# A change to a kernel

A Trainium2 kernel in raw Bass. Each change is traced through the code before it is run; then its result is given, and at the end why.

## The inputs

From the reference program:

~~~python
kernel_name = 'mk_xattn_ffn_d4_seqx_r4_c5ddf2'
~~~

The reference program's inputs, by name, type and shape:

~~~text
x: float32 [8, 256, 256]
ctx_768: float32 [8, 256, 192]
L0_xattn_Wv: float32 [128, 256]
L0_xattn_bv: float32 [128]
L0_xattn_Wt: float32 [128, 192]
L0_xattn_bt: float32 [128]
L0_ffn_shared_up: float32 [2, 128, 256]
L0_ffn_shared_down: float32 [2, 256, 128]
L0_ffn_routed_up: float32 [16, 128, 256]
L0_ffn_routed_down: float32 [16, 256, 128]
L0_ffn_router_w: float32 [16, 256]
L1_xattn_Wq: float32 [256, 1024]
L1_xattn_Wk: float32 [192, 1024]
L1_xattn_Wv: float32 [192, 1024]
L1_xattn_Wo: float32 [1024, 256]
L1_xattn_bo: float32 [256]
L1_ffn_w_gate: float32 [1024, 256]
L1_ffn_w_up: float32 [1024, 256]
L1_ffn_w_down: float32 [256, 1024]
L2_xattn_Wq: float32 [256, 512]
L2_xattn_Wk: float32 [192, 512]
L2_xattn_Wv: float32 [192, 512]
L2_xattn_Wo: float32 [512, 256]
L2_xattn_bo: float32 [256]
L2_ffn_Wv: float32 [256, 256]
L2_ffn_bv: float32 [256]
L2_ffn_Wg: float32 [8, 256]
L2_ffn_bg: float32 [8]
L2_ffn_Wp: float32 [8, 8, 256]
L2_ffn_alpha: float32 []
L2_ffn_g_r: float32 [8]
L2_ffn_b_r: float32 [8]
L2_ffn_g_c: float32 [8]
L2_ffn_b_c: float32 [8]
L2_ffn_W1: float32 [8, 32, 256]
L2_ffn_b1: float32 [8, 32]
L2_ffn_W2: float32 [8, 256, 32]
L2_ffn_b2: float32 [8, 256]
L3_xattn_W_d2v: float32 [256, 192]
L3_xattn_b_d2v: float32 [256]
L3_xattn_W_img: float32 [256, 256]
L3_xattn_b_img: float32 [256]
L3_xattn_W_txt: float32 [256, 256]
L3_xattn_b_txt: float32 [256]
L3_xattn_W_att0: float32 [128, 256]
L3_xattn_b_att0: float32 [128]
L3_xattn_W_att1: float32 [128, 256]
L3_xattn_b_att1: float32 [128]
L3_xattn_W_f1: float32 [1024, 512]
L3_xattn_b_f1: float32 [1024]
L3_xattn_W_f2: float32 [256, 1024]
L3_xattn_b_f2: float32 [256]
L3_ffn_Wr: float32 [256, 8]
L3_ffn_br: float32 [8]
L3_ffn_W1: float32 [8, 256, 1024]
L3_ffn_b1: float32 [8, 1024]
L3_ffn_W2: float32 [8, 1024, 256]
L3_ffn_b2: float32 [8, 256]
~~~

## The kernel

This version passes the check below. Parts that the changes do not touch are left out, as marked.

~~~python
import concourse.bass as bass
from concourse import mybir
from concourse.alu_op_type import AluOpType as ALU
from contextlib import ExitStack
F32 = mybir.dt.float32
BF16 = mybir.dt.bfloat16
F32R = mybir.dt.float32r
I32 = mybir.dt.int32
ACT = mybir.ActivationFunctionType
AX = mybir.AxisListType.X
ds = bass.ds
P = 128
D = 256
KD = D // P
# ... lines 15 to 17 left out
NT = T // P
CH = 512
NC = T // CH
TPC = CH // P
# ... lines 22 to 32 left out
        self.sem, self.n, self.loop = sem, 0, None
# ... lines 34 to 44 left out
    def step(self, eng, ins):
        self.mark(ins)
        self.wait(eng)
# ... lines 48 to 53 left out
        outer, K.sem = K.sem, take
        emit(K)
        K.sem = outer
# ... lines 57 to 70 left out
    K.x_in = [K.sem(f"start_x{c}") for c in range(NC)]
# ... lines 72 to 74 left out
        def _(sp):
            for c in range(NC):
                sp.dma_start(K.X[:, c * TPC:(c + 1) * TPC, :], rows[:, c * TPC:(c + 1) * TPC, :]).then_inc(K.x_in[c], 16)
        @block.vector
        def _(dve):
            dve.memset(K.zero[:], 0.0)
            dve.memset(K.blank[:], 0.0).then_inc(blank0, 1)
            dve.wait_ge(blank0, 1)
            dve.memset(K.blank[:, D:D + 1].bitcast(I32), ABSENT)
        @block.gpsimd
        def _(pool):
            pool.memset(K.ident[:], 0.0).then_inc(id0, 1)
            pool.memset(K.ones[:], 1.0)
            pool.memset(K.round[:], ROUND)
            pool.wait_ge(id0, 1)
            pool.affine_select(out=K.ident[:], in_=K.ident[:], compare_op=ALU.not_equal, fill=1.0, base=0,
                               pattern=[[-1, P]], channel_multiplier=1).then_inc(id0, 1)
            pool.wait_ge(id0, 2)
            pool.tensor_copy(K.identb[:], K.ident[:])
# ... lines 94 to 97 left out
        def _(sp):
            sp.dma_start(K.a["out"].rearrange("b (h p) d -> p (b h) d", p=P), K.X[:]).then_inc(stored, 16)
            sp.wait_ge(stored, 16)
# ... lines 101 to 104 left out
        self.K = K
        small = ctx.enter_context(K.nc.sbuf_tensor(f"{name}_small", [P, 6, NT], F32))
        self.mean2, self.dif, self.var, self.std, self.rstd, self.nmr = (small[:, i, :] for i in range(6))
        self.counted, self.coef_ok, self.std_ok = (K.sem(f"{name}_{x}") for x in ("stats", "coef", "std"))
    def vector(self, dve, have_stats):
        K, o = self.K, self.K.dve_order
# ... lines 111 to 128 left out
    def factors(self, t):
        return self.rstd[:, ds(t, 1)], self.nmr[:, ds(t, 1)]
def layernorm(K, name, load=None, keep=None, have_stats=False, maxima=None, constants=None):
    nc, X, XT, bank = K.nc, K.X, K.XT, K.bank
# ... lines 133 to 135 left out
        norm = Normaliser(K, name, ctx)
        xn = ctx.enter_context(nc.sbuf_tensor(name + "_xn", [P, U, G, D], F32))
        xn_ready, t_done, t_read, kept = (K.sem(f"{name}_{x}") for x in ("xn", "tdone", "tread", "kept"))
# ... lines 139 to 145 left out
                def _(sp):
                    load(sp)
            if constants:
                @block.gpsimd
                def _(pool):
                    constants(pool)
            if keep is not None:
                @block.gpsimd
                def _(pool):
                    def body(g, u):
                        pool.wait_ge(xn_ready, G * (g + 1))
                        pool.tensor_copy(keep[:, ds(g * G, G), :], xn[:, u, :, :]).then_inc(kept, 1)
                    groups(pool, body)
# ... lines 159 to 195 left out
            def _(pe):
                def body(g, u):
                    pe.wait_ge(xn_ready, G * (g + 1))
                    pe.wait_ge(t_read, KD * g)
                    for k in range(KD):
                        for j in range(G):
                            last = pe.transpose(bank[u * KD + k][:, j * P:(j + 1) * P], xn[:, u, j, k * P:(k + 1) * P], K.ident[:])
                        last.then_inc(t_done, 1)
                groups(pe, body)
# ... lines 205 to 213 left out
        self.K, self.first, self.last, self.raw = K, first, last, raw
# ... lines 215 to 217 left out
        self.loaded = {i: K.sem(f"{name}_loaded{i}") for i in range(first, last)}
# ... lines 219 to 223 left out
        lo, hi = piece * self.PIECE, (piece + 1) * self.PIECE
# ... lines 225 to 229 left out
        return sum(len(self.parts(p)) for p in range(pieces))
# ... lines 231 to 245 left out
        lo, hi = self.span(i)
        act.activation(self.q[:, lo:hi], self.raw[:, lo:hi], ACT.Abs, accum_out=sums[:, i:i + 1]).then_inc(summed, 1)
    def low(self, pool, piece):
        for i, lo, hi in self.parts(piece):
# ... lines 250 to 252 left out
        for i, lo, hi in self.parts(piece):
# ... lines 254 to 260 left out
    def step(self, pool, n):
        piece = n // 3
        if n % 3 == 0:
            self.low(pool, piece)
        elif n % 3 == 1:
            self.compare_high(pool, piece)
        else:
            self.combine(pool, piece)
# ... lines 269 to 276 left out
    nc, a, X, XT, CT, bank, ternary = K.nc, K.a, K.X, K.XT, K.CT, K.bank, K.ternary
# ... lines 278 to 280 left out
        def sb(n, shape, dt=F32):
            return ctx.enter_context(nc.sbuf_tensor("l0x_" + n, shape, dt))
        wv, wt, bv, bt = sb("wv", [P, KD, HV]), sb("wt", [P, 2, HV]), sb("bv", [P, 1]), sb("bt", [P, 1])
        vT, tT, sq = sb("vT", [P, 2, CH]), sb("tT", [P, 2, CH]), sb("sq", [P, 2, 2, CH])
        norm, rn = sb("norm", [P, 2, 2 * TPC]), sb("rn", [P, 2, 2 * TPC])
# ... lines 286 to 288 left out
        loaded = K.sem("l0x_loaded")
        xn, small, share = sb("xn", [P, 2, TPC, D]), sb("small", [P, 6, NT]), sb("share", [P, NW])
        mean2, dif, var, std, rstd, nmr = (small[:, n, :] for n in range(6))
        HALF = NT // 2
        var_ok, std_ok, xn_ok, t_done, t_read, share_ok = (K.sem("l0x_" + n) for n in ("var", "std", "xn", "tdone", "tread", "share"))
# ... lines 294 to 297 left out
            def _(sp):
                load_rows(sp, wv, a["L0_xattn_WvT"], loaded)
                load_rows(sp, wt, a["L0_xattn_WtT"], loaded)
                sp.dma_start(bv[:], a["L0_xattn_bv"].rearrange("(p a) -> p a", a=1)).then_inc(loaded, 16)
                sp.dma_start(bt[:], a["L0_xattn_bt"].rearrange("(p a) -> p a", a=1)).then_inc(loaded, 16)
                load_rows(sp, CT, a["ctxT"], K.ctx_loaded)
                sp.dma_start(CT[HALF_C:P, 1, :], a["ctxT"][P:DC, :]).then_inc(K.ctx_loaded, 16)
                ternary.load(sp)
                back.load(sp)
            @block.gpsimd
            def _(pool):
                for i, (_, rows, cols) in enumerate(TERNARY):
                    last = pool.memset(share[:, i:i + 1], 1.0 / (rows * cols))
                last.then_inc(share_ok, 1)
# ... lines 312 to 442 left out
                def factors(h):
                    w = slice(h * HALF, (h + 1) * HALF)
                    dve.wait_ge(std_ok, h + 1)
                    o.step(dve, dve.reciprocal(rstd[:, w], std[:, w]))
                    o.step(dve, dve.scalar_tensor_tensor(nmr[:, w], mean2[:, w], -0.5, rstd[:, w], ALU.mult, ALU.mult))
                def normalise(c):
                    if c >= 2:
                        dve.wait_ge(t_done, KD * (c - 1))
                    for j in range(TPC):
                        t = c * TPC + j
                        dve.tensor_scalar(xn[:, c % 2, j, :], X[:, t, :], rstd[:, t:t + 1], nmr[:, t:t + 1], ALU.mult, ALU.add).then_inc(xn_ok, 1)
# ... lines 454 to 512 left out
    nc, a, X, XT, bank, ternary = K.nc, K.a, K.X, K.XT, K.bank, K.ternary
    NS, ER, TOP = 2, 16, 4
    E = NS + ER
# ... lines 516 to 519 left out
        def sb(n, shape, dt=F32):
            return ctx.enter_context(nc.sbuf_tensor("l0f_" + n, shape, dt))
        wr, gates = sb("wr", [P, KD, ER]), sb("gates", [P, NT, E])
        XH, XL = sb("xh", [P, KD, T], F32R), sb("xl", [P, KD, T], F32R)
        xn = sb("xn", [P, 2, TPC, D])
        lg, vals, top, rep = sb("lg", [P, NT, ER]), sb("vals", [P, NT, W]), sb("top", [P, NT, 8]), sb("rep", [P, NT, W])
        ex, mask, mx, sm = sb("ex", [P, NT, ER]), sb("mask", [P, NT, ER]), sb("mx", [P, NT, 1]), sb("sm", [P, NT, 1])
        wu, wd = [sb(f"wu{s}", [P, D]) for s in range(2)], [sb(f"wd{s}", [P, D]) for s in range(2)]
        wu_r = [[sb(f"wu{part}{s}", [P, D], F32R) for part in ("hi", "lo")] for s in range(2)]
        wd_r = [[sb(f"wd{part}{s}", [P, D], F32R) for part in ("hi", "lo")] for s in range(2)]
        h, h_hi, h_lo = sb("h", [P, 2, CH]), sb("hhi", [P, 2, CH], F32R), sb("hlo", [P, 2, CH], F32R)
        norm = Normaliser(K, "l0f_ln", ctx)
        back = TernaryWeights(K, ctx, "l0f_back", FRONT_TERNARY, len(TERNARY), K.raw[:, 0:6144])
        xn_ok, t_done, t_read, x_hi, x_lo, logits, sh, xp, ones_ok, wr_in = (
            K.sem("l0f_" + n) for n in ("xn", "tdone", "tread", "xhi", "xlo", "logits", "shifted", "exp", "ones", "wrin"))
        up_done, gelu_done, hi_done, lo_done, y_done, added, w_hi, w_ok = (
            K.sem("l0f_" + n) for n in ("updone", "gelu", "hi", "lo", "ydone", "added", "whi", "wok"))
        loaded = [K.sem(f"l0f_loaded{s}") for s in range(2)]
# ... lines 538 to 688 left out
                def normalise(c):
                    if c >= 2:
                        dve.wait_ge(t_done, KD * (c - 1))
                    for j in range(TPC):
                        rstd, nmr = norm.factors(c * TPC + j)
                        dve.tensor_scalar(xn[:, c % 2, j, :], X[:, c * TPC + j, :], rstd, nmr, ALU.mult, ALU.add).then_inc(xn_ok, 1)
                def rest(n):
                    c = n % NC
                    dve.wait_ge(hi_done, n + 1)
                    if n >= 2:
                        dve.wait_ge(y_done, n - 1)
                    dve.tensor_tensor(h_lo[:, c % 2, :], h[:, c % 2, :], h_hi[:, c % 2, :].bitcast(F32), ALU.subtract).then_inc(lo_done, 1)
# ... lines 701 to 749 left out
def load_attention_weights(K, eng, name, free=None):
    long, H = ATTENTION[name]
    n = 0
    for i, (w, part) in enumerate(zip(attention_raw(K, H), ("Wq", "Wk", "Wv", "Wo"))):
# ... lines 754 to 761 left out
    K.raw_needed[name] = K.raw_count
# ... lines 763 to 765 left out
    LOADED = 16 * 5
    def __init__(self, K, ctx):
        def sb(n, shape, dt=F32):
            return ctx.enter_context(K.nc.sbuf_tensor("view_" + n, shape, dt))
        self.K = K
        self.x = K.raw[:, 4096:8192].rearrange("p (k t) -> p k t", k=KD)
        self.q, self.lift = sb("q", [P, KD, T], BF16), sb("lift", [P, 2, KD, CH])
        self.weights, self.bias = sb("w", [P, TERNARY_AT[8] - TERNARY_AT[3]], BF16), sb("bias", [P, 6])
        self.staged = [sb(f"staged{i}", [P, CH]) for i in range(2)]
        self.item, self.part, self.wide, self.s, self.inv = sb("item", [P, 3]), sb("part", [P, 2, 2 * NC]), sb("wide", [P, 3]), sb("s", [P, 3]), sb("inv", [P, 3])
        self.row, self.top, self.scale = sb("row", [1, 3, P]), sb("top", [1, 3]), sb("scale", [P, 4])
        self.loaded, self.item_ok, self.top_ok, self.s_ok, self.inv_ok, self.scale_ok, self.lifted, self.quantised, self.part_ok = (
            K.sem("view_" + n) for n in ("loaded", "item", "top", "s", "inv", "scale", "lifted", "quantised", "part"))
# ... lines 779 to 785 left out
        for n, lo, hi in (("d2v", 0, 2), ("img", 2, 4), ("att0", 4, 5), ("att1", 5, 6)):
# ... lines 787 to 789 left out
        cols = TERNARY[i][2]
# ... lines 791 to 797 left out
        lo, hi, w = ((0, 1, 3), (1, 2, 4), (2, 4, 6))[g]
        dve.tensor_scalar(self.scale[:, lo:hi], self.K.wscale[:, w:w + hi - lo], self.s[:, one], None, ALU.mult).then_inc(self.scale_ok, 1)
def cross_attention(K, name, have_stats, ctx_max=None, following=None, vision=None):
    nc, a, X, CT, bank = K.nc, K.a, K.X, K.CT, K.bank
# ... lines 802 to 809 left out
    with ExitStack() as ctx:
        def sb(n, shape, dt=F32):
            return ctx.enter_context(nc.sbuf_tensor(f"{name}_{n}", shape, dt))
        wq, wk, wv, wo = ([sb(n + part, [P, kt, cols], F32R) for part in ("hi", "lo")]
                          for n, kt, cols in (("wq", KD, HD), ("wk", 2, HD), ("wv", 2, HD), ("wo", HP, D)))
        raw_q, raw_k, raw_v, raw_o = attention_raw(K, H)
        bo = sb("bo", [P, D])
        norm = Normaliser(K, name, ctx)
# ... lines 818 to 820 left out
        xn = [flat[:, 3072 + s * 512:3584 + s * 512].rearrange("p (t d) -> p t d", t=QT) for s in range(2)]
        xhi, xlo = ([sb(f"{n}{s}", [P, KD, S], F32R) for s in range(2)] for n in ("xhi", "xlo"))
# ... lines 823 to 828 left out
        w_hi, wqk_lo, wv_lo, wo_lo, w_zero, bo_ok, split_done = (
            K.sem(f"{name}_{x}") for x in ("whi", "wqklo", "wvlo", "wolo", "wzero", "bo", "split"))
        xn_ok, xlo_ok, c_hi, c_ok, unit_done, unit_read = (
            K.sem(f"{name}_{x}") for x in ("xn", "xlo", "chi", "c", "unitdone", "unitread"))
        s_done = [K.sem(f"{name}_sdone{i}") for i in range(2)]
        pv_done = [K.sem(f"{name}_pvdone{i}") for i in range(2)]
        max_done, exp_done, rs_ok, norm_ok, t_done, pt_ok = (
            K.sem(f"{name}_{x}") for x in ("maxdone", "expdone", "rs", "normed", "tdone", "pt"))
        o_hi, o_lo, y_done, x_bo, x_added = (K.sem(f"{name}_{x}") for x in ("ohi", "olo", "ydone", "xbo", "xadded"))
# ... lines 838 to 858 left out
        before = {}
# ... lines 860 to 865 left out
        with nc.Block() as block:
# ... lines 867 to 1006 left out
            def _(act):
# ... lines 1008 to 1012 left out
                def copy(u):
# ... lines 1014 to 1027 left out
                    elif kind == "w":
# ... lines 1029 to 1035 left out
                        elif g == 1:
                            for b in range(2):
                                last = act.activation(view.x[:, half, c * CH + b * S:c * CH + (b + 1) * S], place[u][:, b * S:(b + 1) * S], ACT.Identity,
                                                      bias=view.bias[:, 2 + half:3 + half], scale=view.scale[:, 1:2], accum_out=K.avg[:, half, 2 * c + b:2 * c + b + 1])
# ... lines 1040 to 1091 left out
            def _(dve):
# ... lines 1093 to 1095 left out
                def normalise(b):
                    if b >= 2:
                        dve.wait_ge(unit_done, number["x", b - 2] + 1)
                    for j in range(QT):
                        rstd, nmr = norm.factors(b * QT + j)
                        dve.tensor_scalar(xn[b % 2][:, j, :], X[:, b * QT + j, :], rstd, nmr, ALU.mult, ALU.add).then_inc(xn_ok, 1)
                def low_x(b):
                    dve.wait_ge(unit_read, number["x", b] + 1)
                    dve.tensor_tensor(xlo[b % 2][:], place["x", b][:].rearrange("p (a s) -> p a s", a=2), xhi[b % 2][:].bitcast(F32),
                                      ALU.subtract).then_inc(xlo_ok, 1)
# ... lines 1106 to 1196 left out
            def _(pool):
# ... lines 1198 to 1215 left out
                def bias(b):
# ... lines 1217 to 1260 left out
def l1_ffn(K):
    nc, a, X, bank = K.nc, K.a, K.X, K.bank
    N, G = 1024, TPC
    KN = N // P
    with ExitStack() as ctx:
        def sb(n, shape, dt=F32):
            return ctx.enter_context(nc.sbuf_tensor("l1f_" + n, shape, dt))
        q = sb("q", [P, TERNARY_AT[3]], BF16)
        qg, qu, qd = (q[:, TERNARY_AT[i]:TERNARY_AT[i + 1]].rearrange("p (k n) -> p k n", n=TERNARY[i][2]) for i in range(3))
        norm = Normaliser(K, "l1f_ln", ctx)
        xn, xq, XQ = sb("xn", [P, 2, G, D]), sb("xq", [P, 2, G, D]), sb("xq_t", [P, KD, T], BF16)
        inv, scl, sg, su = sb("inv", [P, NT]), sb("scl", [P, NT]), sb("sg", [P, NT]), sb("su", [P, NT])
        g, h, hq, hT = sb("g", [P, 2, N]), sb("h", [P, 2, N]), sb("hq", [P, 2, N]), sb("hT", [P, 2, KN, P], BF16)
        amax, hscl, down = sb("amax", [P, NT]), sb("hscl", [P, NT]), sb("down", [P, NT])
        minus = sb("minus", [P, 1])
        loaded, const, xn_ok, x_max, x_scl, xq_ok, x_turned, xT_ok, factors = (
            K.sem("l1f_" + n) for n in ("loaded", "const", "xn", "xmax", "xscl", "xq", "xturned", "xt", "factors"))
        gate_done, up_done, gate_ok, h_ok, hscl_ok, lifted, turned, hT_ok, y_done, added, down_ok = (
            K.sem("l1f_" + n) for n in ("gate", "up", "gateok", "hok", "hscl", "lifted", "turned", "htok", "ydone", "added", "down"))
        gb, ub, tb, yb, xb = bank[0:2], bank[2:4], bank[4:6], bank[6], bank[7]
        with nc.Block() as block:
            @block.sync
            def _(sp):
                sp.dma_start(q[:], K.qweights[:, 0:TERNARY_AT[3]]).then_inc(loaded, 16)
                sp.wait_ge(loaded, 16)
            @block.gpsimd
            def _(pool):
                def normalise(c):
                    if c >= 2:
                        pool.wait_ge(xq_ok, G * (c - 1))
                        pool.wait_ge(x_max, c - 1)
                    for j in range(G):
                        rstd, nmr = norm.factors(c * G + j)
                        pool.tensor_scalar(xn[:, c % 2, j, :], X[:, c * G + j, :], rstd, nmr, ALU.mult, ALU.add).then_inc(xn_ok, 1)
# ... lines 1295 to 1367 left out
            def _(act):
# ... lines 1369 to 1372 left out
                def silu(t, half):
# ... lines 1374 to 1378 left out
                def lift_hidden(t):
# ... lines 1380 to 1382 left out
                    act.activation(hq[:, t % 2, :], h[:, t % 2, :], ACT.Identity, bias=K.round[:], scale=hscl[:, t:t + 1]).then_inc(lifted, 1)
                def copy_turned(t):
                    if t >= 2:
                        act.wait_ge(y_done, t - 1)
                    for half in range(2):
                        act.wait_ge(turned, 2 * t + half + 1)
                        act.activation(hT[:, t % 2, half * TPC:(half + 1) * TPC, :].rearrange("p i n -> p (i n)"), tb[half][:],
                                       ACT.Identity, bias=minus[:]).then_inc(hT_ok, 1)
# ... lines 1391 to 1408 left out
            def _(dve):
                o = K.dve_order
                def row_scales(c):
                    w = slice(c * G, (c + 1) * G)
                    dve.wait_ge(xn_ok, G * (c + 1))
                    dve.tensor_reduce(inv[:, w], xn[:, c % 2, :, :], AX, ALU.max, apply_absolute_value=True).then_inc(x_max, 1)
# ... lines 1415 to 1417 left out
                    dve.tensor_scalar(sg[:, w], inv[:, w], K.wscale[:, 0:1], None, ALU.mult).then_inc(factors, 1)
                    dve.tensor_scalar(su[:, w], inv[:, w], K.wscale[:, 1:2], None, ALU.mult).then_inc(factors, 1)
                def hidden(t):
                    dve.wait_ge(up_done, t + 1)
                    dve.wait_ge(factors, 2 * (t // G + 1))
                    if t >= 2:
                        dve.wait_ge(lifted, t - 1)
                    for half in range(2):
                        w = slice(half * CH, (half + 1) * CH)
                        dve.wait_ge(gate_ok, 2 * t + half + 1)
                        dve.scalar_tensor_tensor(h[:, t % 2, w], ub[half][:], su[:, t:t + 1], g[:, t % 2, w], ALU.mult, ALU.mult).then_inc(h_ok, 1)
                    if t >= 2:
                        add_output(t - 2)
                    dve.wait_ge(h_ok, 2 * (t + 1))
# ... lines 1432 to 1436 left out
                def add_output(t):
                    dve.wait_ge(y_done, t + 1)
                    dve.wait_ge(down_ok, t + 1)
                    dve.scalar_tensor_tensor(X[:, t, :], yb[:, 0:D], down[:, t:t + 1], X[:, t, :], ALU.mult, ALU.add).then_inc(added, 1)
# ... lines 1441 to 1460 left out
def l2_ffn(K):
    nc, a, X, XT, bank = K.nc, K.a, K.X, K.XT, K.bank
    E, INNER, PROJ, TOP = 8, 32, 8, 2
    NH = E * INNER
    N1 = E + NH + E * PROJ
    W = E + 8 - TOP
    HALVES = 2
    TH, CPH = NT // HALVES, NC // HALVES
    with ExitStack() as ctx:
        def sb(n, shape, dt=F32):
# ... lines 1471 to 1489 stand in the diff
            def _(sp):
                n = load_rows(sp, wv, a["L2_ffn_WvT"], loaded) + load_rows(sp, w1, a["L2_ffn_W1cat"], loaded)
                n += load_rows(sp, w2, a["L2_ffn_W2cat"], loaded)
                small = [(bv[:], a["L2_ffn_bv"]), (b1[:, 0:E + NH], a["L2_ffn_b1cat"].partition_broadcast(P)), (b2[:], a["L2_ffn_b2"]),
                         (alpha[:], a["L2_ffn_alpha"].partition_broadcast(P)),
                         (gb[:].rearrange("p a b e -> p (a b e)"), a["L2_ffn_gb"].partition_broadcast(P))]
                for dst, src in small:
                    sp.dma_start(dst, src).then_inc(loaded, 16)
                assert n + 16 * len(small) == LOADED
# ... lines 1499 to 1534 stand in the diff
                        for j in range(TPC):
                            last = pe.transpose(bank[6 + k][:, j * P:(j + 1) * P], hid[:, c * TPC + j, k * P:(k + 1) * P], K.ident[:])
# ... lines 1537 to 1562 stand in the diff
                    if c + 1 < NC:
                        turn_hidden(c + 1)
                    outputs(c, 1)
# ... lines 1566 to 1578 stand in the diff
                def root_var(h):
                    act.wait_ge(var_ok, h + 1)
                    act.activation(var[:], var[:], ACT.Sqrt).then_inc(std_ok, 1)
                def exp_silu(h):
                    act.wait_ge(sh, h + 1)
                    act.activation(ex[:], ex[:], ACT.Exp).then_inc(xp, 1)
                    w = slice(h * TH, (h + 1) * TH)
                    act.activation(hid[:, w, :], r[:, w, E:E + NH], ACT.Silu).then_inc(silu, 1)
                def copy_turned(c):
# ... lines 1588 to 1596 stand in the diff
                act.wait_ge(loaded, LOADED)
                copy_v(0)
                copy_x(2)
                copy_v(1)
                copy_x(3)
                act.activation(alpha[:], alpha[:], ACT.Sigmoid).then_inc(sg, 1)
                root_css(0)
                root_var(0)
                copy_v(2)
                exp_silu(0)
                copy_v(3)
                root_css(1)
                copy_turned(0)
                root_var(1)
# ... lines 1611 to 1616 stand in the diff
                bc, b8 = [P, 2, TH, E], [P, 2 * TH, E]
                zf, zcf = z[:].rearrange("p a t e -> p (a t) e"), zc[:].rearrange("p a t e -> p (a t) e")
                def normalise(c):
                    if c >= 2:
                        dve.wait_ge(t_done, KD * (c - 1))
# ... lines 1622 to 1627 stand in the diff
                        dve.wait_ge(s_done, t + 1)
                        dve.tensor_tensor(r[:, t, :], bank[2 + t % 2][:, 0:N1], b1[:], ALU.add).then_inc(r_ok, 1)
                def choose(h):
                    w = slice(h * TH, (h + 1) * TH)
                    dve.wait_ge(r_ok, TH * (h + 1))
                    pv = r[:, w, E + NH:N1]
                    o.step(dve, dve.tensor_tensor(pv2[:], pv, pv, ALU.mult))
# ... lines 1635 to 1639 left out
                    o.step(dve, dve.tensor_tensor(zcf, zf, mean[:].unsqueeze(2).to_broadcast(b8), ALU.subtract))
# ... lines 1641 to 1645 left out
                    o.step(dve, dve.tensor_tensor(zcf, zcf, var[:].unsqueeze(2).to_broadcast(b8), ALU.mult))
                    o.step(dve, dve.tensor_tensor(zc[:], zc[:], gb[:, 0, :, :].unsqueeze(2).to_broadcast(bc), ALU.mult))
                    o.step(dve, dve.tensor_tensor(zc[:], zc[:], gb[:, 1, :, :].unsqueeze(2).to_broadcast(bc), ALU.add))
                    dve.wait_ge(sg, 1)
                    o.step(dve, dve.scalar_tensor_tensor(vals[:, :, 0:E], zc[:, 1, :, :], alpha[:], zc[:, 0, :, :], ALU.mult, ALU.add))
                    select_top(K, dve, o, vals, top, rep, mask[:], E, TOP)
                    dve.tensor_tensor(ex[:], vals[:, :, 0:E], top[:, :, 0:1].to_broadcast([P, TH, E]), ALU.subtract).then_inc(sh, 1)
                def weigh(h):
                    w = slice(h * TH, (h + 1) * TH)
                    dve.wait_ge(xp, h + 1)
# ... lines 1656 to 1665 stand in the diff
                        xt = X[:, c * TPC + j, :]
                        dve.tensor_tensor(xt, xt, bank[4 + j // 2][:, (j % 2) * D:(j % 2 + 1) * D], ALU.add).then_inc(added, 1)
                    for j in range(TPC):
                        dve.wait_ge(added, TPC * c + j + 1)
                        token_stats(K, dve, c * TPC + j)
                o.mark(dve.memset(vals[:, :, E:W], NEG))
                o.mark(dve.memset(b1[:, E + NH:N1], 0.0))
                norm.vector(dve, K.first < 5)
# ... lines 1674 to 1692 stand in the diff
    n_p = sum(len(parts) for parts, _ in items)
    work = [(x, q, i) for i, (parts, _) in enumerate(items) for x, q in parts]
    with ExitStack() as ctx:
        def sb(n, shape, dt=F32):
            return ctx.enter_context(nc.sbuf_tensor(f"{name}_{n}", shape, dt))
        part_max, item_max = sb("pmax", [P, n_p]) if maxima is None else maxima, sb("imax", [P, n_i])
        top, inv = sb("top", [n_i, 1]), sb("inv", [P, n_i]) if inverse is None else inverse
        maxed, turned, topped, spread, inv_ok, scaled = (K.sem(f"{name}_{x}") for x in ("maxed", "turned", "topped", "spread", "inv", "scaled"))
        with nc.Block() as block:
            @block.vector
            def _(dve):
                o = K.dve_order
                if maxima is None:
                    o.step(dve, dve.memset(part_max[:], 0.0))
                    n = 0
                    for parts, _ in items:
                        for x, q in parts:
# ... lines 1710 to 1713 left out
                for i, (parts, _) in enumerate(items):
# ... lines 1715 to 1734 left out
            def _(pe):
                pe.wait_ge(maxed, n_i)
                pe.transpose(K.bank[0][0:n_i, 0:P], item_max[:], K.ident[:]).then_inc(turned, 1)
                pe.wait_ge(topped, 1)
                pe.matmul(K.bank[1][:, 0:n_i], top[:].to_broadcast([n_i, P]), K.ident[0:n_i, 0:n_i], start=True, stop=True).then_inc(spread, 1)
            @block.scalar
            def _(act):
                act.wait_ge(inv_ok, n_i)
                for x, q, i in work[:-1]:
                    p = x.shape[0]
                    act.activation(x, x, ACT.Identity, bias=K.round[0:p, :], scale=inv[0:p, i:i + 1]).then_inc(scaled, 1)
def bit_linear(K, name, jobs, relu=False, maxima=None):
# ... lines 1747 to 1750 left out
    with ExitStack() as ctx:
        scale = ctx.enter_context(nc.sbuf_tensor(name + "_scale", [P, len(jobs)], F32))
        scale_ok, done, read = K.sem(name + "_scale"), K.sem(name + "_done"), K.sem(name + "_read")
        with nc.Block() as block:
# ... lines 1755 to 1777 left out
            def _(act):
                act.sem_inc(read, R)
                act.wait_ge(scale_ok, len(jobs))
                with act.Fori(0, NC) as c:
                    for u, (j, m) in enumerate(units):
                        out, bias = jobs[j][3], jobs[j][6]
                        act.wait_ge(done, c * len(units) + u + 1)
                        act.activation(out[:, m, ds(c * CH, CH)], K.bank[u % R][:], ACT.Relu if relu else ACT.Identity,
                                       bias=bias[:, m:m + 1], scale=scale[:, j:j + 1]).then_inc(read, 1)
def shared_key_attention(K, name, F, kv, area, avg, maxima):
    nc, bank = K.nc, K.bank
    QT, A = S // P, kv.shape[1]
    R, L = 4, 3
    N = A * B
    sc, tp, yb, kb_t = bank[0:3], bank[3:5], bank[5:7], bank[7]
    with ExitStack() as ctx:
        def sb(n, shape, dt=F32):
            return ctx.enter_context(nc.sbuf_tensor(f"{name}_{n}", shape, dt))
# ... lines 1796 to 1800 left out
        kb_ok, fs_ok, s_done, k_done, kt_ok, max_ok, exp_ok, rs_ok, pr_ok, t_done, pt_ok, y_done, added = (
            K.sem(f"{name}_{x}") for x in ("kb", "fs", "sdone", "kdone", "kt", "max", "exp", "rs", "pr", "tdone", "pt", "ydone", "added"))
        with nc.Block() as block:
            @block.gpsimd
            def _(pool):
                for n in range(N):
                    i, b = divmod(n, B)
                    if n >= 2:
                        pool.wait_ge(k_done, n - 1)
                    pool.tensor_copy(kb[:, n % 2, :], kv[:, i, b * S:(b + 1) * S]).then_inc(kb_ok, 1)
# ... lines 1811 to 1850 left out
            def _(act):
# ... lines 1852 to 1858 left out
                def normalise(n):
                    act.wait_ge(rs_ok, n + 1)
                    for q in range(QT):
                        last = act.activation(pr[:, n % R, q, :], pr[:, n % R, q, :], ACT.Identity, scale=rs[:, n % R, q:q + 1])
                    last.then_inc(pr_ok, 1)
# ... lines 1864 to 1876 left out
            def _(dve):
# ... lines 1878 to 1892 left out
                def factors(n):
                    dve.wait_ge(exp_ok, QT * (n + 1))
                    if n >= R:
                        dve.wait_ge(pr_ok, n - R + 1)
                    o.step(dve, dve.reciprocal(rs[:, n % R, :], sums[:, n % R, :]))
                    dve.tensor_scalar(rs[:, n % R, :], rs[:, n % R, :], 0.1, None, ALU.mult).then_inc(rs_ok, 1)
# ... lines 1899 to 1936 left out
    step = 15
    K.slots_blank_n = 16 * -(-tiles // step)
# ... lines 1939 to 1942 left out
def place_and_route(K, hid, qh, qf2, inv, scale2, bias2, colsum, rows, xT, wr, br, wu, const, out_tables):
    nc, a, X, bank = K.nc, K.a, K.X, K.bank
# ... lines 1945 to 1948 left out
    with ExitStack() as ctx:
        def sb(n, shape, dt=F32):
            return ctx.enter_context(nc.sbuf_tensor("l3t_" + n, shape, dt))
# ... lines 1952 to 1961 left out
        mean2, dif, var, std, rstd, nmr = (coef[:, i, :] for i in range(6))
        q_ok, y_done, x_ok, shift_ok, lifted = (K.sem("l3t_" + n) for n in ("q", "ydone", "x", "shift", "lifted"))
        var_ok, std_ok, coef_ok, xn_ok, t_done, xT_ok = (K.sem("l3t_" + n) for n in ("var", "std", "coef", "xn", "tdone", "xt"))
# ... lines 1965 to 1967 left out
        with nc.Block() as block:
# ... lines 1969 to 1984 left out
            def _(act):
# ... lines 1986 to 1994 left out
                def normalise(c):
                    act.wait_ge(coef_ok, c + 1)
                    for j in range(TPC):
                        t = c * TPC + j
                        act.activation(row[t][:, 0:D], X[:, t, :], ACT.Identity, bias=nmr[:, j:j + 1], scale=rstd[:, j:j + 1]).then_inc(xn_ok, 1)
# ... lines 2000 to 2066 left out
            def _(dve):
# ... lines 2068 to 2091 left out
                def factors(c):
                    dve.wait_ge(std_ok, c + 1)
                    o.step(dve, dve.reciprocal(rstd, std))
                    dve.scalar_tensor_tensor(nmr, mean2, -0.5, rstd, ALU.mult, ALU.mult).then_inc(coef_ok, 1)
# ... lines 2096 to 2165 left out
def routed_tiles(K, name, E, N, wu, wd, b1, b2_src, tile_expert, tile_row, weights, weights_n, chosen):
    nc, bank = K.nc, K.bank
    HT, U, V = N // P, 6, 3
# ... lines 2169 to 2171 left out
    def part(area, at, n, k):
# ... lines 2173 to 2175 left out
    b2, hT = part(1, 0, D, E), [part(1, E * D + u * N, P, HT) for u in range(2)]
    x_in = [K.sem(f"{name}_xin{u}") for u in range(U)]
    acc_in, y_out = ([K.sem(f"{name}_{n}{u}") for u in range(V)] for n in ("accin", "yout"))
    b2_in, x_turned, xT_ok, up_done, w_act, w_dve, hT_act, hT_dve, y_done, y_biased, y_ok, nmax_ok, exp_ok = (
# ... lines 2180 to 2183 left out
    with ExitStack() as ctx:
        def sb(n, shape):
            return ctx.enter_context(nc.sbuf_tensor(f"{name}_{n}", shape, F32))
        nmax, sums, gate, ex = sb("nmax", [P, V]), sb("sums", [P, V]), sb("gate", [P, V]), sb("ex", [P, V, E])
# ... lines 2188 to 2326 left out
def l3_both(K):
    nc, a, X, XT, CT, bank = K.nc, K.a, K.X, K.XT, K.CT, K.bank
    N = 1024
    KN = N // P
    E = EXPERTS3
    with ExitStack() as ctx:
        def sb(n, shape, dt=F32, c=ctx):
            return c.enter_context(nc.sbuf_tensor("l3x_" + n, shape, dt))
# ... lines 2335 to 2414 left out
            def _(act):
                act.wait_ge(scale_ok, 1)
                for u, (c, m) in enumerate(units):
                    act.wait_ge(done, u + 1)
                    act.activation(hid[:, c, m, :], bank[u % 4][:], ACT.Relu, bias=bias["f1"][:, m:m + 1], scale=scale[:]).then_inc(read, 1)
            @block.vector
            def _(dve):
                dve.tensor_tensor(scale[:], s[:, 4:5], wsc["f1"], ALU.mult).then_inc(scale_ok, 1)
                dve.wait_ge(summed, 1)
                dve.tensor_scalar(colsum[:], bank[7][:, 0:D], Q_LIFT, None, ALU.mult)
                for u, (c, m) in enumerate(units):
                    dve.wait_ge(read, u + 1)
                    dve.tensor_reduce(hid_max[:, u:u + 1], hid[:, c, m, :], AX, ALU.max, apply_absolute_value=True)
            @block.gpsimd
            def _(pool):
                for t in range(NT):
                    pool.tensor_copy(slot_row(K, t)[:, D:D + 1].bitcast(I32), token[:, t:t + 1])
# ... lines 2432 to 2434 left out
            def _(dve):
                K.dve_order.step(dve, dve.tensor_tensor(out_scale[:, 0:1], s[:, 5:6], wsc["f2"], ALU.mult))
                dve.tensor_scalar(out_scale[:, 1:2], out_scale[:, 0:1], -1.0, None, ALU.mult)
# ... lines 2438 to 2455 left out
        def sb(n, shape, dt=F32):
            return ctx.enter_context(nc.sbuf_tensor(n, shape, dt))
# ... lines 2458 to 2478 left out
                def _(sp):
                    sp.wait_ge(K.ctx_loaded, 48)
# ... lines 2481 to 2538 left out
~~~

## The check

Each version is built for the chip and then run in the instruction-level simulator with its race detector on. The run must end, and the outputs must be finite and agree with the reference within bounds. A version can fail by a data race, a semaphore race, a deadlock, NaN or inf, wrong values, a read of memory that it has not written, or a refusal by the build. The simulator fills memory that was never written with NaN and refuses most reads of bytes that still belong to an earlier tile. The race detector takes semaphore waits and drains, with what follows from them, as order. Queue order serves between TensorE's matmuls and transposes, except in the row-tile case below; on another engine it does not order a compute instruction's write after an earlier compute instruction's read, whatever the distance. It also counts as data races, when nothing orders them, two engines on one PSUM bank and 32-partition quadrant, reads included; two matmuls from different row tiles of one tiling mode into one bank and quadrant; and two Pool instructions in which different Q7 cores both read or both write the same 16 partitions, the cores being counted from each operand's start partition. A wait on an engine's compute instruction covers its earlier compute instructions. Most reads of SBUF or PSUM bytes last written under another tensor's name are refused, padding included.

## Change 1, to the kernel above

~~~diff
--- before.py
+++ after.py
@@ -1471,19 +1471,27 @@
             return ctx.enter_context(nc.sbuf_tensor("l2f_" + n, shape, dt))
         wv, w1, w2 = sb("wv", [P, KD, D]), sb("w1", [P, KD, N1]), sb("w2", [P, KD, D])
         bv, b1, b2 = sb("bv", [P, KD]), sb("b1", [P, N1]), sb("b2", [E, D])
+        wv_r, w1_r, w2_r = ([sb(n + part, [P, KD, cols], F32R) for part in ("hi", "lo")] for n, cols in (("wv", D), ("w1", N1), ("w2", D)))
+        b2_r, ident_r = [sb("b2" + part, [E, D], F32R) for part in ("hi", "lo")], sb("ident_r", [P, P], F32R)
+        xh, xl = (sb(n, [P, 2, KD, CH], F32R) for n in ("xh", "xl"))
         gb, alpha = sb("gb", [P, 2, 2, E]), sb("alpha", [P, 1])
-        xn, vT, r = sb("xn", [P, 2, TPC, D]), sb("vT", [P, NC, KD, CH]), sb("r", [P, NT, N1])
+        xn, r = sb("xn", [P, 2, TPC, D]), sb("r", [P, NT, N1])
+        vT = [sb("vT" + part, [P, NC, KD, CH], F32R) for part in ("hi", "lo")]
         pv2, css = sb("pv2", [P, TH, E * PROJ]), sb("css", [P, TH * E])
         z, zc, mean, var = sb("z", [P, 2, TH, E]), sb("zc", [P, 2, TH, E]), sb("mean", [P, 2 * TH]), sb("var", [P, 2 * TH])
         vals, top, rep = sb("vals", [P, TH, W]), sb("top", [P, TH, 8]), sb("rep", [P, TH, W])
         mask, ex, sm, we = sb("mask", [P, TH, E]), sb("ex", [P, TH, E]), sb("sm", [P, TH, 1]), sb("we", [P, NT, E])
-        hid, hT, weT = sb("hid", [P, NT, NH]), sb("hT", [P, 2, 2, CH]), sb("weT", [E, 2, CH])
+        hid = sb("hid", [P, NT, NH])
+        hT = [sb("hT" + part, [P, 2, 2, CH], F32R) for part in ("hi", "lo")]
+        weT = [sb("weT" + part, [E, 2, CH], F32R) for part in ("hi", "lo")]
         norm = Normaliser(K, "l2f_ln", ctx)
         loaded = K.sem("l2f_loaded")
         xn_ready, t_done, t_read = (K.sem("l2f_" + n) for n in ("xn", "tdone", "tread"))
         names = ("vdone", "vok", "sdone", "rok", "css", "cok", "var", "std", "sh", "xp", "silu", "hok", "turned", "tok", "ydone", "added", "sig")
         v_done, v_ok, s_done, r_ok, css_ok, c_ok, var_ok, std_ok, sh, xp, silu, h_ok, turned, t_ok, y_done, added, sg = (
             K.sem("l2f_" + n) for n in names)
+        we_ok = K.sem("l2f_weok")
+        w_hi, w_ok, x_lo, v_lo, t_lo = (K.sem("l2f_" + n) for n in ("whi", "wok", "xlo", "vlo", "tlo"))
         LOADED = 16 * 8
         with nc.Block() as block:
             @block.sync
@@ -1499,36 +1507,46 @@
                 sp.wait_ge(loaded, LOADED)
             @block.tensor
             def _(pe):
+                def thirds(w, hi, lo):
+                    return [(w[part], x, k) for part, x in ((0, hi), (1, hi), (0, lo)) for k in range(KD)]
                 def turn_rows(c):
                     pe.wait_ge(xn_ready, TPC * (c + 1))
                     if c >= 2:
                         pe.wait_ge(t_read, KD * (c - 1))
+                        pe.wait_ge(x_lo, KD * (c - 1))
                     for k in range(KD):
                         for j in range(TPC):
                             last = pe.transpose(bank[4 + c % 2 * KD + k][:, j * P:(j + 1) * P], xn[:, c % 2, j, k * P:(k + 1) * P], K.ident[:])
                         last.then_inc(t_done, 1)
                 def first_products(c):
                     pe.wait_ge(t_read, KD * (c + 1))
+                    pe.wait_ge(x_lo, KD * (c + 1))
                     if c:
                         pe.wait_ge(v_ok, KD * c)
+                        pe.wait_ge(v_lo, KD * c)
                     for m in range(KD):
-                        for k in range(KD):
-                            last = pe.matmul(bank[m][:], wv[:, k, m * P:(m + 1) * P], XT[:, k, c * CH:(c + 1) * CH], start=k == 0, stop=k == KD - 1)
+                        for i, (w, x, k) in enumerate(thirds(wv_r, xh, xl)):
+                            last = pe.matmul(bank[m][:], w[:, k, m * P:(m + 1) * P], x[:, c % 2, k, :], start=i == 0, stop=i == 3 * KD - 1)
                         last.then_inc(v_done, 1)
+                def second_products(c):
                     pe.wait_ge(v_ok, KD * (c + 1))
+                    pe.wait_ge(v_lo, KD * (c + 1))
                     for j in range(TPC):
                         t = c * TPC + j
                         if t >= 2:
                             pe.wait_ge(r_ok, t - 1)
-                        for k in range(KD):
-                            last = pe.matmul(bank[2 + t % 2][:, 0:N1], vT[:, c, k, j * P:(j + 1) * P], w1[:, k, :], start=k == 0, stop=k == KD - 1)
+                        for i, (w, x, k) in enumerate(thirds(w1_r, *vT)):
+                            last = pe.matmul(bank[2 + t % 2][:, 0:N1], x[:, c, k, j * P:(j + 1) * P], w[:, k, :], start=i == 0, stop=i == 3 * KD - 1)
                         last.then_inc(s_done, 1)
                 def turn_hidden(c):
                     pe.wait_ge(h_ok, c // CPH + 1)
                     pe.wait_ge(v_ok, KD * NC)
+                    pe.wait_ge(v_lo, KD * NC)
                     pe.wait_ge(t_read, KD * NC)
+                    pe.wait_ge(x_lo, KD * NC)
                     if c:
                         pe.wait_ge(t_ok, 3 * c)
+                        pe.wait_ge(t_lo, 3 * c)
                     for j in range(TPC):
                         pe.transpose(bank[0][0:E, j * P:(j + 1) * P], we[:, c * TPC + j, :], K.ident[:])
                     for k in range(2):
@@ -1537,26 +1555,35 @@
                     last.then_inc(turned, 1)
                 def outputs(c, half):
                     pe.wait_ge(t_ok, 3 * (c + 1))
+                    pe.wait_ge(t_lo, 3 * (c + 1))
                     if c:
                         pe.wait_ge(added, TPC * (c - 1) + 2 * half + 2)
                     for j in (2 * half, 2 * half + 1):
                         w = slice(j * P, (j + 1) * P)
                         y = bank[4 + half][:, (j % 2) * D:(j % 2 + 1) * D]
-                        pe.matmul(y, weT[:, c % 2, w], b2[:], start=True, stop=False)
-                        for k in range(2):
-                            pe.matmul(y, hT[:, c % 2, k, w], w2[:, k, :], start=False, stop=False)
+                        for i, (part, x) in enumerate(((0, weT[0]), (1, weT[0]), (0, weT[1]))):
+                            pe.matmul(y, x[:, c % 2, w], b2_r[part][:], start=i == 0, stop=False)
+                        for part, x, k in thirds(w2_r, *hT):
+                            pe.matmul(y, x[:, c % 2, k, w], part[:, k, :], start=False, stop=False)
                         for k in range(KD):
-                            last = pe.matmul(y[:, k * P:(k + 1) * P], vT[:, c, k, w], K.ident[:], start=False, stop=k == KD - 1)
+                            for x in vT:
+                                last = pe.matmul(y[:, k * P:(k + 1) * P], x[:, c, k, w], ident_r[:], start=False, stop=k == KD - 1 and x is vT[1])
                     last.then_inc(y_done, 1)
                 turn_rows(0)
                 turn_rows(1)
-                pe.wait_ge(loaded, LOADED)
+                pe.wait_ge(w_ok, 1)
                 first_products(0)
                 turn_rows(2)
                 first_products(1)
+                pe.wait_ge(w_ok, 2)
+                second_products(0)
                 turn_rows(3)
                 first_products(2)
+                second_products(1)
                 first_products(3)
+                second_products(2)
+                second_products(3)
+                pe.wait_ge(w_ok, 5)
                 turn_hidden(0)
                 for c in range(NC):
                     outputs(c, 0)
@@ -1566,13 +1593,15 @@
             @block.scalar
             def _(act):
                 def copy_x(c):
+                    if c >= 2:
+                        act.wait_ge(v_done, KD * (c - 1))
                     for k in range(KD):
                         act.wait_ge(t_done, KD * c + k + 1)
-                        act.activation(XT[:, k, c * CH:(c + 1) * CH], bank[4 + c % 2 * KD + k][:], ACT.Copy).then_inc(t_read, 1)
+                        act.activation(xh[:, c % 2, k, :], bank[4 + c % 2 * KD + k][:], ACT.Copy).then_inc(t_read, 1)
                 def copy_v(c):
                     for m in range(KD):
                         act.wait_ge(v_done, KD * c + m + 1)
-                        act.activation(vT[:, c, m, :], bank[m][:], ACT.Identity, bias=bv[:, m:m + 1]).then_inc(v_ok, 1)
+                        act.activation(vT[0][:, c, m, :], bank[m][:], ACT.Identity, bias=bv[:, m:m + 1]).then_inc(v_ok, 1)
                 def root_css(h):
                     act.wait_ge(css_ok, h + 1)
                     act.activation(z[:, 1, :, :].rearrange("p t e -> p (t e)"), css[:], ACT.Sqrt, scale=1.0 / PROJ).then_inc(c_ok, 1)
@@ -1588,9 +1617,9 @@
                     act.wait_ge(turned, c + 1)
                     if c >= 2:
                         act.wait_ge(y_done, 2 * (c - 1))
-                    act.activation(weT[:, c % 2, :], bank[0][0:E, :], ACT.Copy).then_inc(t_ok, 1)
+                    act.activation(weT[0][:, c % 2, :], bank[0][0:E, :], ACT.Copy).then_inc(t_ok, 1)
                     for k in range(2):
-                        act.activation(hT[:, c % 2, k, :], bank[6 + k][:], ACT.Copy).then_inc(t_ok, 1)
+                        act.activation(hT[0][:, c % 2, k, :], bank[6 + k][:], ACT.Copy).then_inc(t_ok, 1)
                 norm.scalar(act)
                 copy_x(0)
                 copy_x(1)
@@ -1611,6 +1640,43 @@
                 exp_silu(1)
                 for c in range(1, NC):
                     copy_turned(c)
+            @block.gpsimd
+            def _(pool):
+                def split(w, parts):
+                    for k in range(KD):
+                        pool.tensor_scalar(parts[0][:, k, :], w[:, k, :], 1.0, None, ALU.mult).then_inc(w_hi, 1)
+                def rest(w, parts, n):
+                    pool.wait_ge(w_hi, n)
+                    for k in range(KD):
+                        last = pool.tensor_tensor(parts[1][:, k, :], w[:, k, :], parts[0][:, k, :].bitcast(F32), ALU.subtract)
+                    last.then_inc(w_ok, 1)
+                def normalise(c):
+                    pool.wait_ge(t_done, KD * (c - 1))
+                    for j in range(TPC):
+                        rstd, nmr = norm.factors(c * TPC + j)
+                        pool.tensor_scalar(xn[:, c % 2, j, :], X[:, c * TPC + j, :], rstd, nmr, ALU.mult, ALU.add).then_inc(xn_ready, 1)
+                def weigh(h):
+                    pool.wait_ge(silu, h + 1)
+                    pool.wait_ge(we_ok, h + 1)
+                    w = slice(h * TH, (h + 1) * TH)
+                    hv = hid[:, w, :].rearrange("p t (e i) -> p (t e) i", i=INNER)
+                    pool.tensor_tensor(hv, hv, we[:, w, :].rearrange("p t e -> p (t e)").unsqueeze(2).to_broadcast([P, TH * E, INNER]), ALU.mult).then_inc(h_ok, 1)
+                pool.wait_ge(norm.coef_ok, 2)
+                pool.wait_ge(loaded, LOADED)
+                split(wv, wv_r)
+                split(w1, w1_r)
+                rest(wv, wv_r, 2)
+                rest(w1, w1_r, 4)
+                normalise(2)
+                normalise(3)
+                split(w2, w2_r)
+                pool.tensor_scalar(b2_r[0][:], b2[:], 1.0, None, ALU.mult).then_inc(w_hi, 1)
+                pool.tensor_scalar(ident_r[:], K.ident[:], 1.0, None, ALU.mult).then_inc(w_ok, 1)
+                rest(w2, w2_r, 6)
+                pool.wait_ge(w_hi, 7)
+                pool.tensor_tensor(b2_r[1][:], b2[:], b2_r[0][:].bitcast(F32), ALU.subtract).then_inc(w_ok, 1)
+                weigh(0)
+                weigh(1)
             @block.vector
             def _(dve):
                 o = K.dve_order
@@ -1622,6 +1688,25 @@
                     for j in range(TPC):
                         rstd, nmr = norm.factors(c * TPC + j)
                         dve.tensor_scalar(xn[:, c % 2, j, :], X[:, c * TPC + j, :], rstd, nmr, ALU.mult, ALU.add).then_inc(xn_ready, 1)
+                def low_x(c):
+                    if c >= 2:
+                        dve.wait_ge(v_done, KD * (c - 1))
+                    for k in range(KD):
+                        dve.wait_ge(t_read, KD * c + k + 1)
+                        dve.tensor_tensor(xl[:, c % 2, k, :], bank[4 + c % 2 * KD + k][:], xh[:, c % 2, k, :].bitcast(F32), ALU.subtract).then_inc(x_lo, 1)
+                def low_v(c):
+                    for m in range(KD):
+                        dve.wait_ge(v_ok, KD * c + m + 1)
+                        dve.scalar_tensor_tensor(vT[1][:, c, m, :], bank[m][:], bv[:, m:m + 1], vT[0][:, c, m, :].bitcast(F32),
+                                                 ALU.add, ALU.subtract).then_inc(v_lo, 1)
+                def low_turned(c):
+                    if c >= 2:
+                        dve.wait_ge(y_done, 2 * (c - 1))
+                    dve.wait_ge(t_ok, 3 * c + 1)
+                    dve.tensor_tensor(weT[1][:, c % 2, :], bank[0][0:E, :], weT[0][:, c % 2, :].bitcast(F32), ALU.subtract).then_inc(t_lo, 1)
+                    for k in range(2):
+                        dve.wait_ge(t_ok, 3 * c + k + 2)
+                        dve.tensor_tensor(hT[1][:, c % 2, k, :], bank[6 + k][:], hT[0][:, c % 2, k, :].bitcast(F32), ALU.subtract).then_inc(t_lo, 1)
                 def add_bias(c):
                     for j in range(TPC):
                         t = c * TPC + j
@@ -1656,10 +1741,7 @@
                     o.step(dve, dve.tensor_tensor(ex[:], ex[:], mask[:], ALU.mult))
                     o.step(dve, dve.tensor_reduce(sm[:], ex[:], AX, ALU.add))
                     o.step(dve, dve.reciprocal(sm[:], sm[:]))
-                    o.step(dve, dve.tensor_tensor(we[:, w, :], ex[:], sm[:].to_broadcast([P, TH, E]), ALU.mult))
-                    dve.wait_ge(silu, h + 1)
-                    hv = hid[:, w, :].rearrange("p t (e i) -> p (t e) i", i=INNER)
-                    dve.tensor_tensor(hv, hv, we[:, w, :].rearrange("p t e -> p (t e)").unsqueeze(2).to_broadcast([P, TH * E, INNER]), ALU.mult).then_inc(h_ok, 1)
+                    dve.tensor_tensor(we[:, w, :], ex[:], sm[:].to_broadcast([P, TH, E]), ALU.mult).then_inc(we_ok, 1)
                 def add_outputs(c):
                     for j in range(TPC):
                         dve.wait_ge(y_done, 2 * c + j // 2 + 1)
@@ -1674,19 +1756,29 @@
                 dve.wait_ge(norm.coef_ok, 2)
                 normalise(0)
                 normalise(1)
-                normalise(2)
+                low_x(0)
+                low_x(1)
                 dve.wait_ge(loaded, LOADED)
+                low_v(0)
+                low_x(2)
+                low_v(1)
                 add_bias(0)
-                normalise(3)
+                low_x(3)
+                low_v(2)
                 add_bias(1)
+                low_v(3)
                 choose(0)
                 add_bias(2)
                 weigh(0)
                 add_bias(3)
                 choose(1)
+                low_turned(0)
                 weigh(1)
+                low_turned(1)
                 for c in range(NC):
                     add_outputs(c)
+                    if c + 2 < NC:
+                        low_turned(c + 2)
 def global_quant(K, name, items, maxima=None, inverse=None):
     nc = K.nc
     n_i = len(items)
~~~

### Trace

1. Hunks, in order.
 - Allocations: F32R hi/lo pairs for `wv`, `w1`, `w2`, `b2`, `vT`, `hT`, `weT`; `ident_r`; `xh`/`xl` with two slots; semaphores `we_ok`, `w_hi`, `w_ok`, `x_lo`, `v_lo`, `t_lo`.
 - TensorE: three-term products, `second_products` split out, new waits on `x_lo`, `v_lo`, `t_lo`, `w_ok`.
 - ScalarE: `copy_x`, `copy_v`, `copy_turned` write the high parts. Its call list at lines 1597 to 1610 stands outside the hunks (offset 29 before and after).
 - Pool: new block with `split`, `rest`, `normalise(2)`, `normalise(3)`, `weigh`.
 - VectorE: `low_x`, `low_v`, `low_turned`; `weigh` shortened; new call order.

2. Sizes. `copy_x(3)` and `copy_v(3)` give NC = 4, so T = 2048 and NT = 16; KD = 2, TPC = 4, TH = 8, N1 = 8 + 256 + 64 = 328. The additions come to weights 15488 + ident 512 + xh/xl 16384 + vT 16384 + hT 8192 + weT 4096 = 61056 bytes minus nothing shared. Rechecking the weights: 4096 + 5248 + 4096 + 2048 = 15488, so the sum holds at 61056. That is large growth, but which outer tensors (`K.raw`, `CT`, the vision tensors) live here is left out, so no total can be formed.

3. Operands. `thirds(wv_r, xh, xl)` yields (weight, x, k) six times, start at i = 0 and stop at i = 5. `outputs` starts with `weT[0]` and `b2_r[0]`, adds hT and then vT with `ident_r`; every matmul has both sides F32R. The output is at most 512 fp32 columns, one bank. Pool touches only SBUF, as the Trainium skill's PSUM page demands. `low_x` and `low_v` each have one PSUM tensor input, which that page allows. Nothing illegal here.

4. Weight order on Pool. `split(wv)` makes `w_hi` 2, `split(w1)` 4; `rest(wv, wv_r, 2)` and `rest(w1, w1_r, 4)` wait for just that. `w_ok` becomes 1, 2, then 3 with `ident_r`, 4 with w2, 5 with b2. TensorE waits for 1, 2 and 5, each before the first use of those bytes.

5. Banks. Can VectorE meet ScalarE or TensorE in banks 4 to 7? `low_x` waits `t_read` KD * c + k + 1, after ScalarE's read of that same bank, and `turn_rows(2)` waits `x_lo` 2. Banks 0 and 1: `low_v` follows `v_ok`, and `first_products(c)` waits `v_lo` KD * c. Turned banks: `turn_hidden(c)` waits `t_lo` 3 * c. These pairs are ordered.

6. `xn_ready` now has two incrementing engines. VectorE gives 1 to 4 in `normalise(0)` and 5 to 8 in `normalise(1)`; Pool's `normalise(2)` starts after `pool.wait_ge(t_done, KD * (c - 1))`, that is t_done 2, which follows `turn_rows(0)` and hence only xn_ready 4. Does anything place Pool's four increments after VectorE's `normalise(1)`? Pool's other waits are `coef_ok`, `loaded` and its own `w_hi`; none does. TensorE's wait for 8 in `turn_rows(1)` could be met partly by Pool. In practice Pool does eight weight passes first, so timing favours VectorE, but no wait enforces it. This is a possible semaphore race, left open for ranking.

7. `weigh`. The last product's `o.step` and the `silu` wait went away; Pool waits `silu` and `we_ok` itself. `ex` is read by the last VectorE op of `weigh(0)` and rewritten at the end of `choose(1)`, after many `o.step` waits on later VectorE instructions, which cover it. `sm` is likewise rewritten in `weigh(1)` behind those. That closes.

8. Progress, first trips. VectorE: `low_x(0)`, `low_x(1)` need ScalarE's `copy_x(0)`, `copy_x(1)`: present. `low_v(0)` waits `v_ok` 1 and 2 from `copy_v(0)`, fed by `first_products(0)` after `w_ok` 1. `low_x(2)` waits `t_read` 5 and 6, from `copy_x(2)`, fed by `turn_rows(2)` after Pool's `normalise(2)`. `low_v(1)` takes `v_ok` 3 and 4 from `copy_v(1)`. `add_bias(0)` takes `s_done` 1 to 4 from `second_products(0)`, which only needs `w_ok` 2 and chunk 0. `low_x(3)` takes `t_read` 7 and 8 from `copy_x(3)`. All move.

9. Next on VectorE is `low_v(2)`: `dve.wait_ge(v_ok, KD * c + m + 1)` with c = 2, m = 0 asks for 5. Only `copy_v` increments `v_ok`; `copy_v(0)` and `copy_v(1)` brought it to 4, so `copy_v(2)` must run. Where does ScalarE stand? Its unchanged list reads `copy_x(3)`, the Sigmoid, `root_css(0)`, `root_var(0)`, `copy_v(2)`. So `root_css(0)` comes first, with `act.wait_ge(css_ok, h + 1)`, needing css_ok 1.

10. Who brings `css_ok` to 1? The increment itself is left out, but `css` is built from `pv2`, which `choose(0)` computes after `dve.wait_ge(r_ok, TH * (h + 1))`, r_ok 8. That takes t = 4 to 7 from `add_bias(1)`. VectorE's new list is `low_x(3)`, `low_v(2)`, `add_bias(1)`, `low_v(3)`, `choose(0)`. Both `add_bias(1)` and `choose(0)` stand behind the blocked `low_v(2)`.

11. The cycle: VectorE in `low_v(2)` waits for `copy_v(2)`; ScalarE in `root_css(0)` waits for `choose(0)`; `choose(0)` is behind `low_v(2)` on VectorE's queue. Each queue is in program order, so timing cannot undo it. Before the change VectorE reached `choose(0)` without any `v_ok` wait, so the ScalarE order was harmless; `low_v(3)` before `choose(0)` adds a second knot through `exp_silu(0)`, which needs `sh` from `choose(0)`. TensorE stalls too, in `second_products(1)` at t = 6, where it waits r_ok 5.

12. Weighing. The wait cycle on `v_ok` and `css_ok` is met on every schedule and stops the run. The two-engine `xn_ready` is a fault that depends on timing or on how the detector treats it, and ranks second; space cannot be summed. The forecast is a hang in `l2_ffn`, with VectorE at `low_v(2)` and ScalarE at `root_css(0)`.

Verdict before the run: it deadlocks (chance of passing: 3 in 100).

### Result

The version failed with a semaphore race.

~~~text
SemaphoreRace: Pool (I-14647) increments semaphore 130:l2f_xn from 8 to 9 and is not ordered after PE (I-14043)'s wait for it >= 8, which can be met by DVE (I-14692) (incremented it to 5), DVE (I-14693) (incremented it to 6), DVE (I-14694) (incremented it to 7), DVE (I-14695) (incremented it to 8) and also by DVE (I-14692) (incremented it to 5), DVE (I-14693) (incremented it to 6), DVE (I-14694) (incremented it to 7) and this update: on hardware the wait may pass after either.
~~~

## Trying a fix

Step 6 found it: Pool's `normalise(2)` makes increment 9 of `l2f_xn`, which PE's wait for 8 could count instead of DVE's eighth. Pool needs `t_done` 4, which follows that wait. Steps 9 to 11 hold too: `copy_v(2)` and `copy_v(3)` must precede `root_css(0)`.

~~~diff
--- before.py
+++ after.py
@@ -1629,10 +1629,10 @@
                 copy_v(1)
                 copy_x(3)
+                copy_v(2)
+                copy_v(3)
                 act.activation(alpha[:], alpha[:], ACT.Sigmoid).then_inc(sg, 1)
                 root_css(0)
                 root_var(0)
-                copy_v(2)
                 exp_silu(0)
-                copy_v(3)
                 root_css(1)
                 copy_turned(0)
@@ -1652,5 +1652,5 @@
                     last.then_inc(w_ok, 1)
                 def normalise(c):
-                    pool.wait_ge(t_done, KD * (c - 1))
+                    pool.wait_ge(t_done, 2 * KD)
                     for j in range(TPC):
                         rstd, nmr = norm.factors(c * TPC + j)
~~~

`t_done` 4 comes from `turn_rows(1)`, after its wait for 8, and needs nothing from Pool. With `copy_v(2)` and `copy_v(3)` ahead of `root_css(0)`, `low_v(2)`, `add_bias(1)`, `low_v(3)` and `choose(0)` proceed in turn, and `second_products(1)` gets its `r_ok` counts. No space is added. The remaining risk is a race or a numeric fault in later phases, or in left-out lines of `choose`, that the early stop hid. Chance of passing: 85 in 100.

The patched version passed the check.

The pass shows that the two mends together are enough; neither was run alone, and the patched version was not run on a chip. The fault is cured, but `t_done` 4 makes `normalise(2)` wait for both slots and gives up its overlap with `turn_rows(1)`. "Pool needs `t_done` 4" is stricter than the rule: `t_done` 3 also follows TensorE's wait for 8, and a Pool wait for `xn_ready` 8 beside the old `t_done` wait would order its increments after the ones counted (neither was run). "must precede `root_css(0)`" holds only with VectorE's list kept: `low_v(2)` and `low_v(3)` could follow `choose(0)` instead. That `choose(0)` raises `css_ok` is likely, its line being left out.

## Why change 1 failed

For a wait for at least a count, an increment that it did not count is safe if it is ordered after the wait, or after the increments that the wait counted. The four of Pool's `normalise(2)` were ordered after neither, since t_done 2 follows only xn_ready 4; `normalise(3)` already waited for t_done 4. The message gives the reason: the wait may pass after either set. Before change 1 VectorE alone supplied the `xn_ready` increments that the diff shows, in queue order, which protected this wait.

The wait cycle has its own rule: each engine's queue runs in program order, so a wait cannot be met by an increment that stands behind another wait which only a later instruction of the waiting engine can lead to meeting.

A chip can be harmed by the race too: were Pool's increment early, TensorE could transpose the second slot's last row tile before VectorE wrote it. Pool's eight weight passes make that unlikely (not run).

The trace in hindsight. Step 12 went wrong. Step 6 had the whole fault, but step 12 called it one "that depends on timing or on how the detector treats it" and put it behind the stall. The detector does not need the bad order to happen: in the run Pool's increment came after VectorE's eighth, and the race was still reported. Step 12 also skipped the question of which comes earlier. `normalise(2)` is needed for `turn_rows(2)`, which feeds `low_x(2)`, and VectorE passes that before it blocks in `low_v(2)`. Step 8 already showed this.

The wait cycle of steps 9 to 11 follows from the printed lines, given that `choose(0)` raises `css_ok`, but no run shows it, because the race stopped the first run. The patched version moves `copy_v(2)` and `copy_v(3)` ahead of `root_css(0)`, which breaks that cycle, and it ran to its end. The sizes of step 2 were no obstacle.

To carry over. When a change moves some increments of a semaphore to a second engine, check for every threshold whether the new producer is ordered after the waits that the old one should meet, or after the increments that those waits count. Place such a race and a stall on the same timeline before ranking them.
